# A change to a kernel

A Trainium2 kernel in Tile for eight cores. Each change is traced through the code before it is run; then its result is given, and at the end why.

## The inputs

From the reference program:

~~~python
kernel_name = 'mk_metaformer_d1_conv_nchw384_0df0a3'
~~~

The reference program's inputs, by name, type and shape, before any split over the cores:

~~~text
x: bfloat16 [8, 384, 32, 32]
L0_conv_qkv_w: bfloat16 [384, 1152]
L0_conv_qkv_b: bfloat16 [1152]
L0_conv_proj_w: bfloat16 [384, 384]
L0_conv_proj_b: bfloat16 [384]
L0_conv_mlp_w1: bfloat16 [2, 192]
L0_conv_mlp_b1: bfloat16 [192]
L0_conv_mlp_w2: bfloat16 [192, 8]
L0_conv_mlp_b2: bfloat16 [8]
L0_ffn_W1: bfloat16 [1536, 384]
L0_ffn_b1: bfloat16 [1536]
L0_ffn_W2: bfloat16 [384, 1536]
L0_ffn_b2: bfloat16 [384]
~~~

## The kernel

This version passes the check below.

~~~python
from contextlib import ExitStack
import ml_dtypes
import numpy as np
import concourse.bass as bass
from concourse import mybir
from concourse.libnrt import PhysicalAddress, get_dma_mask_from_physical, logical_to_physical_core_id
F = mybir.dt.float32
B = mybir.dt.bfloat16
ACT = mybir.ActivationFunctionType
ALU = mybir.AluOpType
AX = mybir.AxisListType
ET = mybir.EngineType
LIM = 127.99999
SHIFT = 60.0
SC = 48.0 ** -0.5
def input_shard_spec():
    return {"x": (("core_a", "core_b", "hbm"), None, None, None)}
def fl(ap):
    return ap.rearrange("p a b -> p (a b)")
def _consts():
    u, cc = np.meshgrid(31.0 - np.arange(63), 31.0 - np.arange(64), indexing="ij")
    rel = np.stack([u.reshape(-1), cc.reshape(-1), np.full(4032, 31.0)]).astype(ml_dtypes.bfloat16)
    return rel
def _group_masks():
    p, m = np.arange(128)[:, None], np.arange(12)[None]
    row = m * 128 + p
    m1 = np.stack([(row // 307 == g) / (307.0 * 384.0) for g in range(5)], 1)
    m2 = np.stack([(row[:, :3] // 76 == g) / (76.0 * 1536.0) for g in range(5)], 1)
    return np.concatenate([m1.reshape(128, 60), m2.reshape(128, 15)], 1).astype(np.float32)
def kernel(tc, ins, outs):
    nc = tc.nc
    x = ins["x"]
    qkv_w, qkv_b = ins["L0_conv_qkv_w"], ins["L0_conv_qkv_b"]
    proj_w, proj_b = ins["L0_conv_proj_w"], ins["L0_conv_proj_b"]
    mw1, mb1, mw2 = ins["L0_conv_mlp_w1"], ins["L0_conv_mlp_b1"], ins["L0_conv_mlp_w2"]
    W1, b1, W2, b2 = ins["L0_ffn_W1"], ins["L0_ffn_b1"], ins["L0_ffn_W2"], ins["L0_ffn_b2"]
    egrid = nc.dram_tensor("egrid", [8, 4032], B)
    bgrid = nc.dram_tensor("bgrid", [8, 4032], F)
    reld = nc.inline_tensor(_consts(), "reltab")
    idd = nc.inline_tensor(np.eye(128, dtype=np.float32), "ident")
    idbd = nc.inline_tensor(np.eye(128).astype(ml_dtypes.bfloat16), "identb")
    gmd = nc.inline_tensor(_group_masks(), "gmasks")
    pid = nc.sync.partition_id()
    with tc.sbuf_pool(name="c", bufs=1) as c, tc.sbuf_pool(name="w", bufs=2) as w, \
            tc.psum_pool(name="s", bufs=3) as psS, tc.psum_pool(name="pv", bufs=1) as psV, \
            tc.psum_pool(name="mi", bufs=1) as psM, ExitStack() as st:
        early = st.enter_context(ExitStack())
        ep = early.enter_context(tc.sbuf_pool(name="early", bufs=1))
        ms = st.enter_context(tc.manual_schedule(
            engines={ET.PE, ET.Activation, ET.DVE, ET.Pool, ET.SP}))
        ones = c.tile([128, 128], B, name="ones")
        nc.vector.memset(ones[:], 1.0)
        warm = c.tile([128, 512], B, name="warm")
        nc.vector.memset(warm[:], 1.0)
        rel = ep.tile([128, 4032], B, name="rel")
        w1s = c.tile([128, 192], B, name="w1s")
        for g in range(2):
            nc.sync.dma_start(out=w1s[32 * g:32 * g + 2], in_=mw1[:, :])
            nc.sync.dma_start(out=w1s[32 * g + 2:32 * g + 3], in_=mb1[:].unsqueeze(0))
            nc.gpsimd.dma_start(out=rel[32 * g:32 * g + 3], in_=reld[:, :])
        xt = c.tile([128, 3, 1024], B, name="xt")
        xv = x[0].rearrange("(k p) h w -> p k (h w)", p=128)
        for n in range(2):
            nc.scalar.dma_start(out=xt[:, :, n * 512:(n + 1) * 512], in_=xv[:, :, n * 512:(n + 1) * 512])
        nc.scalar.preload_act_table_set("gelu_and_others")
        idb = c.tile([128, 128], B, name="idb")
        nc.sync.dma_start(out=idb[:], in_=idbd[:, :])
        w2b = c.tile([128, 3, 8], B, name="w2b")
        nc.vector.memset(w2b[:], 0.0)
        wraw = c.tile([128, 3, 1152], B, name="wraw")
        nc.sync.dma_start(out=wraw[:], in_=qkv_w[:, :].rearrange("(k p) n -> p k n", p=128))
        nc.sync.dma_start(out=w2b[:, 0], in_=mw2[0:128, :])
        nc.sync.dma_start(out=w2b[0:64, 1], in_=mw2[128:192, :])
        nc.sync.dma_start(out=w2b[64:128, 2], in_=mw2[128:192, :])
        bqb = c.tile([128, 8], B, name="bqb")
        nc.vector.memset(bqb[:], 0.0)
        for hh in range(2):
            nc.sync.dma_start(
                out=bqb[hh * 64:hh * 64 + 48, 0:4],
                in_=qkv_b[0:384].rearrange("(j e d) -> e d j", e=2, d=48)[hh])
        idf = c.tile([128, 128], F, name="idf")
        nc.sync.dma_start(out=idf[:], in_=idd[:, :])
        w1t = c.tile([128, 3, 1536], B, name="w1t")
        nc.sync.dma_start_transpose(out=w1t[:], in_=W1[:, :])
        w2t = c.tile([128, 12, 384], B, name="w2t")
        nc.sync.dma_start_transpose(out=w2t[:], in_=W2[:, :])
        for hh in range(2):
            nc.sync.dma_start(
                out=bqb[hh * 64:hh * 64 + 48, 4:8],
                in_=qkv_b[768:1152].rearrange("(j e d) -> e d j", e=2, d=48)[hh])
        small = c.tile([128, 18], B, name="small")
        nc.sync.dma_start(out=small[:, 0:3], in_=proj_b[:].rearrange("(k p) -> p k", p=128))
        nc.sync.dma_start(out=small[:, 3:6], in_=b2[:].rearrange("(k p) -> p k", p=128))
        nc.sync.dma_start(out=small[:, 6:18], in_=b1[:].rearrange("(k p) -> p k", p=128))
        gmk = c.tile([128, 75], F, name="gmk")
        nc.sync.dma_start(out=gmk[:], in_=gmd[:, :])
        b2r = c.tile([1, 384], B, name="b2r")
        nc.sync.dma_start(out=b2r[:], in_=b2[:].unsqueeze(0))
        b1r = c.tile([1, 128], B, name="b1r")
        nc.sync.dma_start(out=b1r[:], in_=b1[1408:1536].unsqueeze(0))
        onesf = c.tile([128, 128], F, name="onesf")
        nc.vector.memset(onesf[:], 1.0)
        mhalf = c.tile([128, 4], F, name="mhalf")
        nc.vector.memset(mhalf[:], -0.5)
        w2f = c.tile([128, 3, 32], F, name="w2f")
        nc.vector.memset(w2f[:], 0.0)
        qT = [c.tile([128, 1024], B, name=f"qT{j}") for j in range(4)]
        kT = [c.tile([128, 1024], B, name=f"kT{j}") for j in range(4)]
        vs = [c.tile([128, 8, 2, 64], B, name=f"vs{j}") for j in range(4)]
        wqk = [c.tile([128, 3, 2, 2, 64], B, name=f"wqk{j}") for j in range(4)]
        for j in range(4):
            nc.vector.memset(wqk[j][:, :, :, :, 48:64], 0.0)
            nc.vector.memset(vs[j][:, :, :, 48:64], 1.0)
        wp = c.tile([128, 4, 384], B, name="wp")
        nc.gpsimd.memset(wp[:], 0.0)
        xn = c.tile([128, 3, 1024], B, name="xn", tag="xn")
        hidA = ep.tile([128, 4, 1008], F, name="hidA")
        hidB = ep.tile([128, 2, 1008], F, name="hidB")
        def warmup(ap, n):
            for _ in range(n):
                nc.tensor.matmul(ap, lhsT=ones[:], rhs=warm[:], start=True, stop=True)
        def relmm(i, pre):
            ps = psS.tile([128, 2, 512], F, name="ps", tag="s")
            warmup(ps[:, 0], pre)
            for e in range(1 if i < 4 else 2):
                for m in range(2):
                    g = slice(32 * m, 32 * m + 3)
                    if i < 4:
                        o = i * 1008 + m * 504
                        nc.tensor.matmul(ps[:, m, 0:504], lhsT=w1s[g, 0:128], rhs=rel[g, o:o + 504],
                                         start=True, stop=True)
                    else:
                        o = (2 * e + i - 4) * 1008 + m * 504
                        nc.tensor.matmul(ps[64 * e:64 * e + 64, m, 0:504], lhsT=w1s[g, 128:192],
                                         rhs=rel[g, o:o + 504], start=True, stop=True, skip_group_check=True)
            dst = hidA[:, i] if i < 4 else hidB[:, i - 4]
            nc.scalar.activation(dst.rearrange("p (m f) -> p m f", m=2), ps[:, :, 0:504], ACT.Gelu, scale=1.0 / 31.0)
        gp = []
        def gridmm(kc):
            for m in range(2):
                for q in range(4):
                    hid = hidA[:, q] if kc == 0 else hidB[:, q % 2]
                    nc.tensor.matmul(gp[m][32 * q:32 * q + 32, 0:504], lhsT=w2f[:, 0 if kc == 0 else 1 + q // 2],
                                     rhs=hid[:, m * 504:m * 504 + 504],
                                     start=(kc == 0), stop=(kc == 1), skip_group_check=True)
        def ln_sq(src, n):
            sq = w.tile([128, 3, 512], B, name="sq", tag="sq")
            sl = slice(n * 512, (n + 1) * 512)
            nc.vector.tensor_tensor(sq[:], src[:, :, sl], src[:, :, sl], op=ALU.mult)
            return sq
        def ln_sum(src, n, sq, pool, tag):
            ps = pool.tile([128, 512], F, name="lns", tag=tag)
            for i in range(4):
                for k in range(3):
                    o = n * 512 + i * 128
                    nc.tensor.matmul(ps[:, i:i + 1], lhsT=src[:, k, o:o + 128], rhs=ones[:, 0:1],
                                     start=(k == 0), stop=(k == 2), skip_group_check=True)
            for i in range(4):
                for k in range(3):
                    nc.tensor.matmul(ps[:, 4 + i:5 + i], lhsT=sq[:, k, i * 128:(i + 1) * 128], rhs=ones[:, 0:1],
                                     start=(k == 0), stop=(k == 2), skip_group_check=True)
            return ps
        def ln_small(ps, eps):
            s8 = w.tile([128, 8], F, name="s8", tag="s8")
            nc.vector.tensor_scalar(s8[:], ps[:, 0:8], 1.0 / 384.0, None, op0=ALU.mult)
            hl = w.tile([128, 12], B, name="hl", tag="hl")
            m2 = w.tile([128, 4], F, name="m2", tag="m2")
            nc.vector.tensor_tensor(m2[:], s8[:, 0:4], s8[:, 0:4], op=ALU.mult)
            var = w.tile([128, 4], F, name="var", tag="var")
            nc.vector.tensor_tensor(var[:], s8[:, 4:8], m2[:], op=ALU.subtract)
            nc.vector.tensor_scalar(var[:], var[:], 0.0, eps, op0=ALU.max, op1=ALU.add)
            nc.gpsimd.tensor_tensor(hl[:, 8:12], var[:], mhalf[:], op=ALU.pow)
            nc.vector.tensor_copy(hl[:, 0:4], s8[:, 0:4])
            nc.vector.tensor_tensor(hl[:, 4:8], s8[:, 0:4], hl[:, 0:4], op=ALU.subtract)
            return hl
        def bcol(ap):
            return ap.broadcast_to([128, 128])
        def ln_bm(hl, mb):
            for i in range(4):
                o = mb[:, i * 128:(i + 1) * 128]
                nc.tensor.matmul(o, lhsT=bcol(hl[:, i:i + 1]), rhs=idb[:], start=True, stop=False, skip_group_check=True)
                nc.tensor.matmul(o, lhsT=bcol(hl[:, 4 + i:5 + i]), rhs=idb[:], start=False, stop=True, skip_group_check=True)
        def ln_br(hl, rb):
            for i in range(4):
                nc.tensor.matmul(rb[:, i * 128:(i + 1) * 128], lhsT=bcol(hl[:, 8 + i:9 + i]), rhs=idb[:],
                                 start=True, stop=True, skip_group_check=True)
        def ln_d(src, n, mb):
            d = w.tile([128, 3, 512], B, name="d", tag="d")
            nc.vector.tensor_tensor(d[:], src[:, :, n * 512:(n + 1) * 512], mb.unsqueeze(1).broadcast_to([128, 3, 512]),
                                    op=ALU.subtract)
            return d
        def ln_r(rb, act):
            rs = w.tile([128, 512], B, name="rs", tag="rs")
            if act:
                nc.scalar.activation(rs[:], rb, ACT.Copy)
            else:
                nc.vector.tensor_copy(rs[:], rb)
            return rs
        def ln_m(dst, n, d, rs):
            nc.vector.tensor_tensor(dst[:, :, n * 512:(n + 1) * 512], d[:], rs[:].unsqueeze(1).broadcast_to([128, 3, 512]),
                                    op=ALU.mult)
        def wpad(j):
            for t in range(2):
                nc.gpsimd.tensor_copy(wqk[j][:, :, t, :, 0:48],
                                      wraw[:, :, t * 384 + j * 96:t * 384 + j * 96 + 96].rearrange("p k (e d) -> p k e d", e=2))
        def rev(n):
            hi = 1023 - n * 512
            lo = hi - 512
            return slice(hi, lo if lo >= 0 else None, -1)
        def qk_mm(j, t, n, ps):
            for k in range(3):
                nc.tensor.matmul(ps, lhsT=fl(wqk[j][:, k, t]), rhs=xn[:, k, n * 512:(n + 1) * 512],
                                 start=(k == 0), stop=(k == 2))
        wps = psM.tile([128, 512], F, name="wps", tag="mi")
        warmup(wps[:], 8)
        bqf = c.tile([128, 4], F, name="bqf")
        sq0 = ln_sq(xt, 0)
        sq1 = ln_sq(xt, 1)
        relmm(0, 0)
        relmm(1, 2)
        relmm(2, 2)
        st0 = ln_sum(xt, 0, sq0, psM, "mi")
        hl0 = ln_small(st0, 1e-6)
        relmm(3, 2)
        st1 = ln_sum(xt, 1, sq1, psV, "pv")
        hl1 = ln_small(st1, 1e-6)
        nc.vector.tensor_copy(w2f[:, :, 0:8], w2b[:])
        nc.vector.tensor_copy(bqf[:], bqb[:, 0:4])
        mb0 = psS.tile([128, 2, 512], F, name="mb0", tag="s")
        warmup(mb0[:, 0], 2)
        ln_bm(hl0, mb0[:, 0])
        ln_br(hl0, mb0[:, 1])
        d0 = ln_d(xt, 0, mb0[:, 0])
        rs0 = ln_r(mb0[:, 1], True)
        ln_m(xn, 0, d0, rs0)
        relmm(4, 2)
        relmm(5, 2)
        wpad(0)
        gp.append(psV.tile([128, 512], F, name="gp0", tag="pv"))
        gp.append(psM.tile([128, 512], F, name="gp1", tag="mi"))
        gridmm(0)
        mb1 = psS.tile([128, 2, 512], F, name="mb1", tag="s")
        ln_bm(hl1, mb1[:, 0])
        ln_br(hl1, mb1[:, 1])
        d1 = ln_d(xt, 1, mb1[:, 0])
        rs1 = ln_r(mb1[:, 1], True)
        ln_m(xn, 1, d1, rs1)
        nc.scalar.preload_act_table_set("natural_log_exp_and_others")
        gridmm(1)
        kq0 = psS.tile([128, 2, 512], F, name="kq0", tag="s")
        warmup(kq0[:, 0], 1)
        qk_mm(0, 1, 0, kq0[:, 0])
        qk_mm(0, 0, 0, kq0[:, 1])
        nc.scalar.activation(kT[0][:, 0:512], kq0[:, 0], ACT.Copy)
        nc.scalar.activation(qT[0][:, rev(0)], kq0[:, 1], ACT.Identity, bias=bqf[:, 0:1])
        gm = c.tile([128, 2], F, name="gm")
        for m in range(2):
            nc.vector.tensor_reduce(gm[:, m:m + 1], gp[m][:, 0:504], AX.X, ALU.max)
        nc.vector.tensor_tensor(gm[:, 0:1], gm[:, 0:1], gm[:, 1:2], op=ALU.max)
        for j in range(1, 4):
            wpad(j)
        smf = c.tile([128, 18], F, name="smf")
        pbf, b2f, b1f = smf[:, 0:3], smf[:, 3:6], smf[:, 6:18]
        for hh in range(2):
            nc.sync.dma_start(
                out=wp[hh * 64:hh * 64 + 48],
                in_=proj_w[:, :].rearrange("(j e d) n -> e d j n", e=2, d=48)[hh])
        early.close()
        att = st.enter_context(ExitStack())
        ptp = att.enter_context(tc.sbuf_pool(name="pt", bufs=20, reuse_waits="tile"))
        ea = att.enter_context(tc.sbuf_pool(name="ea", bufs=1, reuse_waits="tile"))
        E = [ea.tile([128, 2, 63, 32], B, name=f"E{j}") for j in range(4)]
        gr = c.tile([1, 32], F, name="gr")
        gz = c.tile([128, 1], F, name="gz")
        gr4 = c.tile([1, 4, 32], F, name="gr4")
        nbias = c.tile([128, 1], F, name="nbias")
        eg = c.tile([128, 2, 504], B, name="eg")
        def gmax():
            tp = psS.tile([128, 2, 512], F, name="tp", tag="s")
            nc.tensor.transpose(tp[0:1, 0, 0:128], gm[:, 0:1], idf[:])
            nc.vector.tensor_reduce(gr[:], tp[0:1, 0, 0:128].rearrange("p (q h) -> p h q", q=4), AX.X, ALU.max)
            nc.vector.tensor_copy(gr4[:], gr[:].unsqueeze(1).broadcast_to([1, 4, 32]))
            nc.tensor.matmul(tp[:, 1, 0:1], lhsT=fl(gr4[:]), rhs=onesf[0:1, 0:1], start=True, stop=True)
            nc.vector.tensor_scalar(nbias[:], tp[:, 1, 0:1], -1.0, SHIFT, op0=ALU.mult, op1=ALU.add)
            nc.vector.tensor_copy(gz[:], gp[1][:, 503:504])
        def egrid_exp():
            for m in range(2):
                nc.scalar.activation(eg[:, m], gp[m][:, 0:504], ACT.Exp, bias=nbias[:, 0:1])
            for q in range(4):
                (nc.sync if q % 2 else nc.gpsimd).dma_start(out=egrid[:, q * 1008:(q + 1) * 1008],
                                                            in_=fl(eg[32 * q:32 * q + 8]))
            for lo, hi in ((16, 32), (32, 60), (0, 16)):
                for e in range(2):
                    for a in range(4):
                        (nc.gpsimd if lo == 16 and e else nc.sync).dma_start(
                            out=E[0][32 * a:32 * a + 32, e, lo:hi],
                            in_=bass.AP(tensor=egrid, offset=e * 4032 + (a + lo) * 64,
                                        ap=[[1, 32], [64, hi - lo], [1, 32]]))
            for j in range(1, 4):
                for a in range(4):
                    nc.sync.dma_start(
                        out=E[j][32 * a:32 * a + 32].rearrange("p e r w -> p (e r) w")[:, 0:123],
                        in_=bass.AP(tensor=egrid, offset=2 * j * 4032 + a * 64, ap=[[1, 32], [64, 123], [1, 32]]))
        def kq1():
            ps = psS.tile([128, 2, 512], F, name="kq1", tag="s")
            qk_mm(0, 1, 1, ps[:, 0])
            qk_mm(0, 0, 1, ps[:, 1])
            nc.vector.tensor_copy(kT[0][:, 512:1024], ps[:, 0])
            nc.vector.tensor_scalar(qT[0][:, rev(1)], ps[:, 1], bqf[:, 0:1], None, op0=ALU.add)
        def mi_tile(pv):
            if pv:
                return psV.tile([128, 512], F, name="mip", tag="pv")
            return psM.tile([128, 512], F, name="mim", tag="mi")
        def q_proj(j, n, pv=False):
            ps = mi_tile(pv)
            qk_mm(j, 0, n, ps[:])
            return lambda: nc.vector.tensor_scalar(qT[j][:, rev(n)], ps[:], bqf[:, j:j + 1], None, op0=ALU.add)
        def k_proj(j, n, pv=False):
            ps = mi_tile(pv)
            qk_mm(j, 1, n, ps[:])
            return lambda: nc.vector.tensor_copy(kT[j][:, n * 512:(n + 1) * 512], ps[:])
        def v_proj(j, n, pv=False):
            ps = mi_tile(pv)
            for i in range(4):
                kt = 4 * n + i
                for k in range(3):
                    nc.tensor.matmul(ps[:, i * 96:(i + 1) * 96], lhsT=xn[:, k, kt * 128:(kt + 1) * 128],
                                     rhs=wraw[:, k, 768 + j * 96:864 + j * 96], start=(k == 0), stop=(k == 2),
                                     skip_group_check=True)
            return lambda: nc.vector.tensor_copy(vs[j][:, 4 * n:4 * n + 4, :, 0:48],
                                                 ps[:, 0:384].rearrange("p (t e d) -> p t e d", t=4, e=2))
        oT = [c.tile([128, 1024], B, name=f"oT{j}") for j in range(4)]
        def norm_a(j, n, pv):
            ou = w.tile([128, 512], B, name="ou", tag="ou")
            nc.vector.tensor_copy(ou[:], pv[:])
            return ou
        def norm_b(ou, mi=False):
            lp = mi_tile(not mi)
            for q in range(4):
                nc.tensor.matmul(lp[:, 2 * q:2 * q + 2], lhsT=ou[:, q * 128:(q + 1) * 128], rhs=sel[:],
                                 start=True, stop=True, skip_group_check=True)
            return lp
        def norm_c(lp):
            lr = w.tile([128, 8], F, name="lr", tag="lr")
            nc.vector.reciprocal(lr[:], lp[:, 0:8])
            lb = w.tile([128, 8], B, name="lb", tag="lb")
            nc.vector.tensor_copy(lb[:], lr[:])
            return lb
        def norm_d(lb, mi=False):
            rb = mi_tile(not mi)
            for q in range(4):
                for hh in range(2):
                    nc.tensor.matmul(rb[64 * hh:64 * hh + 64, q * 128:(q + 1) * 128],
                                     lhsT=lb[:, 2 * q + hh:2 * q + hh + 1].broadcast_to([128, 64]), rhs=idb[:],
                                     start=True, stop=True, skip_group_check=True)
            return rb
        def norm_e(j, n, rb, ou):
            nc.vector.tensor_tensor(oT[j][:, rev(1 - n)], rb[:], ou[:], op=ALU.mult)
        nq = c.tile([128, 4, 2], F, name="nq")
        nqf = c.tile([128, 2], F, name="nqf")
        chk = c.tile([1, 8], F, name="chk")
        flag = c.tile([1, 1], mybir.dt.int32, name="flag")
        def norms_sq(j):
            sqs = []
            for i, src in enumerate((qT[j], kT[j])):
                sq = w.tile([128, 1024], B, name=f"nsq{i}", tag=f"nsq{i}")
                nc.vector.tensor_tensor(sq[:], src[:], src[:], op=ALU.mult)
                sqs.append(sq)
            nsq[j] = sqs
        def norms_mm(j, pv=False):
            ps = mi_tile(pv)
            for i, sq in enumerate(nsq.pop(j)):
                for b in range(8):
                    o = 16 * i + 2 * b
                    nc.tensor.matmul(ps[:, o:o + 2], lhsT=sq[:, b * 128:(b + 1) * 128], rhs=hsel[:],
                                     start=True, stop=True, skip_group_check=True)
            return lambda: nc.vector.tensor_reduce(nq[:, j], ps[:, 0:32].rearrange("p (i f) -> p i f", i=2), AX.X, ALU.max)
        nsq = {}
        def check_a(pv=False):
            nc.vector.tensor_reduce(nqf[:], nq[:].rearrange("p j i -> p i j"), AX.X, ALU.max)
            ps = mi_tile(pv)
            nc.tensor.transpose(ps[0:1, 0:128], nqf[:, 0:1], idf[:])
            nc.tensor.transpose(ps[0:1, 128:256], nqf[:, 1:2], idf[:])
            nc.tensor.transpose(ps[0:1, 256:384], gz[:], idf[:])
            def ev():
                nc.vector.tensor_reduce(chk[:, 0:2], ps[0:1, 0:256].rearrange("p (i f) -> p i f", i=2), AX.X, ALU.max)
                dd = c.tile([1, 8], F, name="dd")
                nc.vector.tensor_tensor(dd[:], gr[:, 0:8], ps[0:1, 288:296], op=ALU.subtract)
                nc.vector.tensor_reduce(chk[:, 2:3], dd[:], AX.X, ALU.max)
                nc.vector.tensor_scalar(chk[:, 3:4], chk[:, 0:1], chk[:, 1:2], SC * SC, op0=ALU.mult, op1=ALU.mult)
                nc.vector.tensor_scalar(chk[:, 2:3], chk[:, 2:3], -1.0, SHIFT + 71.0, op0=ALU.mult, op1=ALU.add)
                nc.vector.tensor_scalar(chk[:, 2:3], chk[:, 2:3], 0.0, None, op0=ALU.max)
                nc.vector.tensor_tensor(chk[:, 4:5], chk[:, 2:3], chk[:, 2:3], op=ALU.mult)
                nc.vector.tensor_scalar(chk[:, 5:6], chk[:, 3:4], 4.0, chk[:, 4:5], op0=ALU.mult, op1=ALU.subtract)
                nc.vector.tensor_scalar(chk[:, 6:7], chk[:, 3:4], -400.0, chk[:, 5:6], op0=ALU.add, op1=ALU.max)
                nc.vector.tensor_scalar(chk[:, 7:8], chk[:, 6:7], 0.0, None, op0=ALU.is_gt)
                nc.vector.tensor_copy(flag[:], chk[:, 7:8])
            return ev
        def check_load():
            flagv.append(nc.values_load(flag[:], engines=(ET.PE, ET.Activation, ET.DVE, ET.Pool, ET.SP), min_val=0, max_val=1))
        flagv = []
        nm1 = c.tile([128, 5], F, name="nm1")
        nm2 = c.tile([128, 5], F, name="nm2")
        gms = c.tile([128, 75], F, name="gms")
        def bin_sums(pv=False):
            ps = mi_tile(pv)
            for m in range(12):
                for k in range(3):
                    nc.tensor.matmul(ps[:, m:m + 1], lhsT=w1t[:, k, m * 128:(m + 1) * 128], rhs=ones[:, 0:1],
                                     start=(k == 0), stop=(k == 2), skip_group_check=True)
            for m in range(3):
                for k in range(12):
                    nc.tensor.matmul(ps[:, 12 + m:13 + m], lhsT=w2t[:, k, m * 128:(m + 1) * 128], rhs=ones[:, 0:1],
                                     start=(k == 0), stop=(k == 11), skip_group_check=True)
            def ev():
                for o, n in ((0, 12), (12, 3)):
                    v = slice(5 * o, 5 * (o + n))
                    nc.vector.tensor_tensor(gms[:, v].rearrange("p (g m) -> p g m", g=5),
                                            gmk[:, v].rearrange("p (g m) -> p g m", g=5),
                                            ps[:, o:o + n].unsqueeze(1).broadcast_to([128, 5, n]), op=ALU.mult)
            return ev
        def bin_means(pv=False):
            ps = mi_tile(pv)
            nc.tensor.matmul(ps[:, 0:75], lhsT=onesf[:], rhs=gms[:], start=True, stop=True)
            def ev():
                nc.vector.tensor_reduce(nm1[:], ps[:, 0:60].rearrange("p (g m) -> p g m", g=5), AX.X, ALU.add)
                nc.vector.tensor_reduce(nm2[:], ps[:, 60:75].rearrange("p (g m) -> p g m", g=5), AX.X, ALU.add)
            return ev
        def bin_apply(wt, g, gs, nm):
            v = wt[:, :, g * gs:(g + 1) * gs]
            nc.vector.tensor_scalar(v, v, nm[:, g:g + 1], 1e30, op0=ALU.subtract, op1=ALU.mult)
            nc.vector.tensor_scalar(v, v, 1.0, -1.0, op0=ALU.min, op1=ALU.max)
        def vbias(pv=False):
            ps = mi_tile(pv)
            for m in range(3):
                for j in range(4):
                    nc.tensor.matmul(ps[:, m:m + 1], lhsT=wp[:, j, m * 128:(m + 1) * 128], rhs=bqb[:, 4 + j:5 + j],
                                     start=(j == 0), stop=(j == 3), skip_group_check=True)
            def ev():
                nc.vector.tensor_copy(smf[:], small[:])
                nc.vector.tensor_tensor(pbf, pbf, ps[:, 0:3], op=ALU.add)
            return ev
        t = c.tile([128, 3, 1024], B, name="t")
        tn = c.tile([128, 3, 1024], B, name="tn", tag="xn")
        def proj(n, m):
            ps = psS.tile([128, 512], F, name="psp", tag="s")
            sl = slice(n * 512, (n + 1) * 512)
            nc.tensor.matmul(ps[:], lhsT=idb[:], rhs=xt[:, m, sl], start=True, stop=False)
            for j in range(4):
                nc.tensor.matmul(ps[:], lhsT=wp[:, j, m * 128:(m + 1) * 128], rhs=oT[j][:, sl],
                                 start=False, stop=(j == 3))
            nc.scalar.activation(t[:, m, sl], ps[:], ACT.Identity, bias=pbf[:, m:m + 1])
        def proj_sq(n, m):
            sl = slice(n * 512, (n + 1) * 512)
            if n not in sq2:
                sq2[n] = w.tile([128, 3, 512], B, name="sq", tag="sq")
            nc.vector.tensor_tensor(sq2[n][:, m], t[:, m, sl], t[:, m, sl], op=ALU.mult)
        l2, sq2 = {}, {}
        def ln2_a(n):
            st_ = ln_sum(t, n, sq2[n], psM, "mi")
            l2[n] = ln_small(st_, 1e-5)
        def ln2_b(n):
            mb = psS.tile([128, 2, 512], F, name="mb2", tag="s")
            ln_bm(l2[n], mb[:, 0])
            ln_br(l2[n], mb[:, 1])
            d = ln_d(t, n, mb[:, 0])
            rs = ln_r(mb[:, 1], True)
            ln_m(tn, n, d, rs)
        def exact_attention():
            Ef = [E[j][:].rearrange("p e r w -> p (e r w)").bitcast(F) for j in range(4)]
            relx = E[0][:].rearrange("p e r w -> p (e r w)")
            hA = Ef[1][:, 0:1008]
            bgs = Ef[1][:, 1008:2016].rearrange("p (m f) -> p m f", m=2)
            sb = Ef[0][:, 0:1024]
            pe_ = Ef[1][:, 0:1024]
            st_ = w.tile([128, 8], F, name="lr", tag="lr")
            gx = [psV.tile([128, 512], F, name="gx0", tag="pv"), psM.tile([128, 512], F, name="gx1", tag="mi")]
            nc.sync.dma_start(out=relx[0:3], in_=reld[:, :])
            for q in range(4):
                for half in range(2):
                    ch = 128 if half == 0 else 64
                    ps = psS.tile([128, 2, 512], F, name="psx", tag="s")
                    for m in range(2):
                        o = q * 1008 + m * 504
                        nc.tensor.matmul(ps[0:ch, m, 0:504], lhsT=w1s[0:3, half * 128:half * 128 + ch],
                                         rhs=relx[0:3, o:o + 504], start=True, stop=True)
                    nc.scalar.activation(hA[0:ch].rearrange("p (m f) -> p m f", m=2), ps[0:ch, :, 0:504], ACT.Gelu,
                                         scale=1.0 / 31.0)
                    for m in range(2):
                        nc.tensor.matmul(gx[m][32 * q:32 * q + 32, 0:504], lhsT=w2f[0:ch, half],
                                         rhs=hA[0:ch, m * 504:m * 504 + 504], start=(half == 0), stop=(half == 1),
                                         skip_group_check=True)
            for m in range(2):
                nc.vector.tensor_copy(bgs[:, m], gx[m][:, 0:504])
            for q in range(4):
                nc.sync.dma_start(out=bgrid[:, q * 1008:(q + 1) * 1008], in_=fl(bgs[32 * q:32 * q + 8]))
            nc.scalar.preload_act_table_set("natural_log_exp_and_others")
            for h in range(8):
                j, hh = h // 2, h % 2
                r = slice(64 * hh, 64 * hh + 64)
                bw = Ef[2 + h % 2][:, 0:1920].rearrange("p (r w) -> p r w", w=32)
                for a in range(4):
                    nc.sync.dma_start(out=bw[32 * a:32 * a + 32],
                                      in_=bass.AP(tensor=bgrid, offset=h * 4032 + a * 64, ap=[[1, 32], [64, 60], [1, 32]]))
                for qb in range(8):
                    ps = psS.tile([128, 2, 512], F, name="psx", tag="s")
                    for m in range(2):
                        nc.tensor.matmul(ps[:, m], lhsT=qT[j][r, qb * 128:(qb + 1) * 128],
                                         rhs=kT[j][r, m * 512:(m + 1) * 512], start=True, stop=True)
                    nc.vector.scalar_tensor_tensor(sb, in0=fl(ps[:]), scalar=SC, in1=fl(bw[:, 4 * qb:4 * qb + 32]),
                                                   op0=ALU.mult, op1=ALU.add)
                    nc.vector.tensor_reduce(st_[:, 0:1], sb, AX.X, ALU.max)
                    nc.vector.tensor_scalar(st_[:, 1:2], st_[:, 0:1], -1.0, None, op0=ALU.mult)
                    nc.scalar.activation(pe_, sb, ACT.Exp, bias=st_[:, 1:2])
                    nc.vector.tensor_reduce(st_[:, 2:3], pe_, AX.X, ALU.add)
                    nc.vector.reciprocal(st_[:, 3:4], st_[:, 2:3])
                    nc.vector.tensor_scalar(pe_, pe_, st_[:, 3:4], None, op0=ALU.mult)
                    pt_ = psS.tile([128, 2, 512], F, name="ptx", tag="s")
                    for kt in range(8):
                        nc.tensor.transpose(fl(pt_[:])[:, kt * 128:(kt + 1) * 128], pe_[:, kt * 128:(kt + 1) * 128], idf[:])
                    pb = ptp.tile([128, 2, 512], B, name="p")
                    nc.scalar.activation(fl(pb[:]), fl(pt_[:]), ACT.Copy)
                    po = psV.tile([128, 512], F, name="pox", tag="pv")
                    for kt in range(8):
                        nc.tensor.matmul(po[r, 0:128], lhsT=vs[j][:, kt, hh], rhs=fl(pb[:])[:, kt * 128:(kt + 1) * 128], start=(kt == 0), stop=(kt == 7))
                    hi = 1023 - 128 * qb
                    nc.vector.tensor_copy(oT[j][r, hi:(hi - 128 if hi >= 128 else None):-1], po[r, 0:128])
        units = [(j, n, kt) for j in range(4) for n in range(2) for kt in range(8)]
        N = len(units)
        C = N // 2
        fill, dve = {}, {}
        def at(step, f, *a):
            fill.setdefault(step, []).append((f, a))
        def dv(step, f, *a):
            dve.setdefault(step, []).append((f, a))
        at(0, bin_sums)
        at(1, bin_means)
        at(1, v_proj, 0, 0, True)
        at(2, v_proj, 0, 1)
        at(2, q_proj, 1, 0, True)
        at(3, k_proj, 1, 0)
        at(3, k_proj, 1, 1, True)
        at(4, v_proj, 1, 0)
        at(4, v_proj, 1, 1, True)
        at(5, q_proj, 1, 1)
        for j in (2, 3):
            b0 = 8 * (j - 1)
            for i, (f, n) in enumerate(((q_proj, 0), (k_proj, 0), (k_proj, 1), (v_proj, 0), (v_proj, 1), (q_proj, 1))):
                at(b0 + i, f, j, n)
        at(22, vbias)
        for j, (c0, c1) in enumerate(((8, 23), (11, 24), (24, 25), (25, 26))):
            dv(c0, norms_sq, j)
            at(c1, norms_mm, j)
        at(28, check_a)
        dv(30, check_load)
        for g in range(5):
            dv((3, 3, 4, 4, 5)[g], bin_apply, w1t, g, 307, nm1)
            dv((9, 10, 12, 14, 18)[g], bin_apply, w2t, g, 76, nm2)
        stile, ptile, pvt = {}, {}, {}
        def qk(i):
            j, n, kt = units[i]
            s = psS.tile([128, 2, 512], F, name="s", tag="s")
            qo = 512 * (1 - n)
            for hh in range(2):
                r = slice(64 * hh, 64 * hh + 64)
                nc.tensor.matmul(s[:, hh], lhsT=kT[j][r, kt * 128:(kt + 1) * 128], rhs=qT[j][r, qo:qo + 512],
                                 start=True, stop=True)
            stile[i] = s
        def soft(i):
            p = ptp.tile([128, 2, 512], B, name="p")
            nc.scalar.activation(p[:], stile.pop(i)[:], ACT.Exp, scale=SC)
            ptile[i] = p
        def mult(i):
            j, n, kt = units[i]
            p = ptile[i]
            ro = 4 * kt + 16 * (1 - n)
            ew = E[j][:, :, ro:ro + 16].rearrange("p e a b -> p e (a b)")
            (nc.gpsimd if i % 8 in ((0, 2, 5) if i >= 16 else (0, 4)) and i < N - 5 else nc.vector).tensor_tensor(p[:], p[:], ew, op=ALU.mult)
        def pvm(i):
            j, n, kt = units[i]
            if kt == 0 and (j, n) not in pvt:
                pvt[j, n] = psV.tile([128, 512], F, name="pv", tag="pv")
            pv = pvt[j, n]
            p = ptile.pop(i)
            for hh in range(2):
                nc.tensor.matmul(pv[64 * hh:64 * hh + 64, :], lhsT=vs[j][:, kt, hh], rhs=p[:, hh],
                                 start=(kt == 0), stop=(kt == 7), skip_group_check=True)
        qk(0)
        qk(1)
        gmax()
        nc.vector.memset(w1t[:, :, 1535:1536], 0.0)
        nc.vector.memset(w2t[:, :, 380:384], 0.0)
        hsel = c.tile([128, 2], B, name="hsel")
        nc.vector.memset(hsel[:], 0.0)
        nc.vector.memset(hsel[0:64, 0:1], 1.0)
        nc.vector.memset(hsel[64:128, 1:2], 1.0)
        sel = c.tile([128, 2], B, name="sel")
        nc.vector.tensor_copy(sel[:, 0:1], idf[:, 48:49])
        nc.vector.tensor_copy(sel[:, 1:2], idf[:, 112:113])
        MS = 4
        evs, nstate = [], None
        nmul = npv = 0
        mulcy = {}
        cy = 0
        while cy < C or npv < N - 8 or nstate:
            if cy < C:
                soft(2 * cy)
                if cy == 0:
                    egrid_exp()
                soft(2 * cy + 1)
                if cy == 0:
                    kq1()
                if cy + 1 < C:
                    qk(2 * cy + 2)
                    qk(2 * cy + 3)
            step = nstate[0] if nstate else 0
            if step == 1:
                nstate[3] = norm_a(nstate[1], nstate[2], pvt.pop((nstate[1], nstate[2])))
            elif step == 2:
                lb = norm_c(nstate[4])
                rb = norm_d(lb)
            for f in evs:
                f()
            evs = []
            for f, a in dve.pop(cy, []):
                f(*a)
            todo = []
            if cy >= MS:
                cap = min(N, 2 * cy)
                todo = list(range(nmul, min(cap, nmul + 4)))
            for i in todo[:1]:
                mult(i)
                mulcy[i] = cy
            if step == 2:
                norm_e(nstate[1], nstate[2], rb, nstate[3])
            for i in todo[1:]:
                mult(i)
                mulcy[i] = cy
            nmul += len(todo)
            fs = fill.pop(cy, [])
            for f, a in fs:
                evs.append(f(*a))
            if step == 1:
                nstate[4] = norm_b(nstate[3])
                nstate[0] = 2
            else:
                done = None
                if step == 2:
                    done = nstate
                    nstate = None
                if npv < N - 8 and npv + 3 in mulcy and mulcy[npv + 3] < cy - 1 + (2 if cy >= C else 0):
                    for i in range(npv, npv + 4):
                        pvm(i)
                    npv += 4
                    j, n, kt = units[npv - 1]
                    if kt == 7 and (j, n) != (3, 0):
                        nstate = [1, j, n, None, None]
            cy += 1
        ou0 = norm_a(3, 0, pvt.pop((3, 0)))
        for i in range(nmul, N):
            mult(i)
        sq2[0] = w.tile([128, 3, 512], B, name="sq", tag="sq")
        with tc.If(flagv[0] > 0) as cmp_:
            exact_attention()
            for m in range(3):
                proj(0, m)
                proj_sq(0, m)
        with cmp_.Else():
            pvt[3, 1] = psM.tile([128, 512], F, name="pv31", tag="mi")
            for i in range(npv, npv + 4):
                pvm(i)
            lp0 = norm_b(ou0)
            lb0 = norm_c(lp0)
            for i in range(npv + 4, N - 2):
                pvm(i)
            rb0 = norm_d(lb0)
            norm_e(3, 0, rb0, ou0)
            for i in range(N - 2, N):
                pvm(i)
            ou = norm_a(3, 1, pvt.pop((3, 1)))
            proj(0, 0)
            lb = norm_c(norm_b(ou))
            proj(0, 1)
            proj_sq(0, 0)
            rb = norm_d(lb)
            norm_e(3, 1, rb, ou)
            proj(0, 2)
            proj_sq(0, 1)
            proj_sq(0, 2)
        att.close()
        proj(1, 0)
        ln2_a(0)
        proj(1, 1)
        proj(1, 2)
        ln2_b(0)
        for m in range(3):
            proj_sq(1, m)
        ln2_a(1)
        lt = st.enter_context(tc.sbuf_pool(name="late", bufs=1, reuse_waits="tile"))
        def gscale(mx, tp, tag):
            mx1 = c.tile([128, 1], F, name="mx1" + tag)
            nc.vector.tensor_reduce(mx1[:], mx[:], AX.X, ALU.max)
            nc.tensor.matmul(tp, lhsT=mx1[:, 0:1].broadcast_to([128, 128]), rhs=idf[:], start=True, stop=True)
            g = c.tile([128, 4], F, name="g" + tag)
            nc.vector.tensor_reduce(g[:, 0:1], tp, AX.X, ALU.max)
            nc.vector.tensor_scalar(g[:, 1:2], g[:, 0:1], 1e-5, 1.0 / 128.0, op0=ALU.add, op1=ALU.mult)
            nc.vector.reciprocal(g[:, 2:3], g[:, 1:2])
            return g[:, 2:3]
        y = lt.tile([128, 12, 1024], B, name="y")
        mx = c.tile([128, 24], F, name="mx")
        def ffn1(n, m, i):
            pool, tag = ((psS, "s"), (psS, "s"), (psS, "s"), (psV, "pv"))[i % 4]
            sl = slice(n * 512, (n + 1) * 512)
            ps = pool.tile([128, 512], F, name="psf", tag=tag)
            last = i == 23
            if last:
                nc.tensor.matmul(ps[:], lhsT=b1r[0:1, :], rhs=warm[0:1, :], start=True, stop=False)
            for k in range(3):
                nc.tensor.matmul(ps[:], lhsT=w1t[:, k, m * 128:(m + 1) * 128], rhs=tn[:, k, sl],
                                 start=(k == 0 and not last), stop=(k == 2))
            if last:
                nc.scalar.activation(y[:, m, sl], ps[:], ACT.Copy)
            else:
                nc.scalar.activation(y[:, m, sl], ps[:], ACT.Identity, bias=b1f[:, m:m + 1])
            nc.vector.tensor_reduce(mx[:, 12 * n + m:12 * n + m + 1], ps[:] if last else y[:, m, sl], AX.X, ALU.max, apply_absolute_value=True)
        for m in range(2):
            ffn1(0, m, m)
        ln2_b(1)
        ev57 = lt.tile([128, 3, 3072], B, name="ev57")
        def sends(cc, items):
            for arm in tc.SwitchCoreId([ET.Pool], n=512):
                r = arm.logical % 8
                def phys(q):
                    return logical_to_physical_core_id(arm.logical - r + q, arm.node_id_4, trn_type="TRN2")
                dst = phys(0)
                pa = PhysicalAddress.from_phys(dst)
                total = {}
                if all(q != r for q, *_ in items):
                    cc.wait_entry_barrier(synchronizes=[items[0][1]])
                for q, d_ap, s_ap, k in items:
                    mask = get_dma_mask_from_physical(phys(q), dst)
                    total.setdefault(k, [0, []])
                    total[k][0] += bin(mask).count("1")
                    total[k][1].append(d_ap)
                    if q == r:
                        cc.remote_dma(d_ap, s_ap, remote_sem=cc.sems[k], pid=pa.pnc, routing_id=pa.rid,
                                      dma_engine_mask=mask)
                if r == 0:
                    for k, (n, aps) in total.items():
                        cc.wait_inc(cc.sems[k], n, acquire=aps)
        ev = [lt.tile([128, 5, 512], B, name=f"ev{i}") for i in range(6)]
        cc = st.enter_context(tc.collective(replica_groups=[list(range(8))],
                                            shared_outs=[ev57[:]] + [e[:] for e in ev], sems=7))
        sends(cc, [(5 + r, ev57[:, r], fl(t[:]), 6) for r in range(3)])
        for k in tc.Switch({ET.SP: pid}, 8):
            if k == 0:
                for r in range(3):
                    nc.sync.dma_start(out=outs[0][5 + r].rearrange("(k p) h w -> p k (h w)", p=128),
                                      in_=ev57[:, r].rearrange("p (k f) -> p k f", k=3))
        for i in range(2, 24):
            ffn1(i // 12, i % 12, i)
        nc.scalar.preload_act_table_set("gelu_and_others")
        accs = [psS.tile([128, 2, 512], F, name=f"acc{o}", tag="s") for o in range(2)]
        acc = [accs[0][:, 0], accs[0][:, 1], accs[1][:, 0], accs[1][:, 1],
               psV.tile([128, 512], F, name="acc2", tag="pv")[:], psM.tile([128, 512], F, name="acc3", tag="mi")[:]]
        gt = psS.tile([128, 2, 512], F, name="gt", tag="s")
        warmup(acc[4], 4)
        warmup(acc[5], 4)
        s1 = gscale(mx, gt[:, 0, 0:128], "1")
        warmup(gt[:, 1], 12)
        for i in range(6):
            nc.tensor.matmul(acc[i], lhsT=b2r[0:1, (i // 2) * 128:(i // 2 + 1) * 128], rhs=warm[0:1, :], start=True, stop=False)
        def ffn2(m, o, n):
            nc.tensor.matmul(acc[2 * o + n], lhsT=w2t[:, m, o * 128:(o + 1) * 128], rhs=y[:, m, n * 512:(n + 1) * 512],
                             start=False, stop=(m == 11))
        for m in range(12):
            for sl in ((slice(0, 512), slice(512, 1024)) if m == 0 else (slice(0, 1024),)):
                nc.scalar.activation(y[:, m, sl], y[:, m, sl], ACT.Gelu, scale=s1)
                nc.vector.tensor_scalar(y[:, m, sl], y[:, m, sl], LIM, None, op0=ALU.min)
            if m < 6:
                for n in range(2):
                    for o in range(3):
                        ffn2(m, o, n)
        pieces = [(o, n) for o in range(3) for n in range(2)]
        z = [lt.tile([128, 512], F, name=f"z{i}") for i in range(6)]
        ob = [lt.tile([128, 512], B, name=f"ob{i}") for i in range(6)]
        mz = c.tile([128, 6], F, name="mz")
        def zev(i):
            nc.scalar.activation(z[i][:], acc[i], ACT.Copy)
            nc.vector.tensor_reduce(mz[:, i:i + 1], acc[i], AX.X, ALU.max, apply_absolute_value=True)
        for i, (o, n) in enumerate(pieces):
            for m in range(6, 12):
                ffn2(m, o, n)
            if i in (1, 3):
                zev(i - 1)
            if i in (1, 3, 4, 5):
                zev(i)
        s2 = gscale(mz, gt[:, 0, 128:256], "2")
        for i, (o, n) in enumerate(pieces):
            nc.vector.tensor_scalar(z[i][:], z[i][:], s2, LIM, op0=ALU.mult, op1=ALU.min)
            nc.vector.scalar_tensor_tensor(ob[i][:], in0=z[i][:], scalar=-LIM, in1=t[:, o, n * 512:(n + 1) * 512],
                                           op0=ALU.max, op1=ALU.add)
        for grp in ((0, 1), (2, 3), (4, 5)):
            sends(cc, [(r, ev[i][:, r], ob[i][:], i) for i in grp for r in range(5)])
        for k in tc.Switch({ET.SP: pid}, 8):
            if k == 0:
                for i, (o, n) in enumerate(pieces):
                    nc.sync.dma_start(
                        out=outs[0][0:5, o * 128:(o + 1) * 128].rearrange(
                            "r p h w -> p r (h w)")[:, :, n * 512:(n + 1) * 512],
                        in_=ev[i][:])
~~~

## The check

Each version is built for the chip and then run in the instruction-level simulator with its race detector on. The run must end, and the outputs must be finite and agree with the reference within bounds. A version can fail by a data race, a semaphore race, a deadlock, NaN or inf, wrong values, a read of memory that it has not written, or a refusal by the build. The simulator fills memory that was never written with NaN and refuses most reads of bytes that still belong to an earlier tile. Tile gives a tile its slot at its first write; tiles of one tag take their slots in the order in which the code first writes them, while other ready work may be reordered; a deadlock over slots is found when the kernel is built.

## Change 1, to the kernel above

~~~diff
--- before.py
+++ after.py
@@ -331,7 +331,7 @@
                                                  ps[:, 0:384].rearrange("p (t e d) -> p t e d", t=4, e=2))
         oT = [c.tile([128, 1024], B, name=f"oT{j}") for j in range(4)]
         def norm_a(j, n, pv):
-            ou = w.tile([128, 512], B, name="ou", tag="ou")
+            ou = w.tile([128, 512], B, name="ou", tag=f"ou{(2 * j + n) % 2}")
             nc.vector.tensor_copy(ou[:], pv[:])
             return ou
         def norm_b(ou, mi=False):
@@ -543,19 +543,18 @@
         at(4, v_proj, 1, 0)
         at(4, v_proj, 1, 1, True)
         at(5, q_proj, 1, 1)
+        queue = []
         for j in (2, 3):
-            b0 = 8 * (j - 1)
-            for i, (f, n) in enumerate(((q_proj, 0), (k_proj, 0), (k_proj, 1), (v_proj, 0), (v_proj, 1), (q_proj, 1))):
-                at(b0 + i, f, j, n)
-        at(22, vbias)
-        for j, (c0, c1) in enumerate(((8, 23), (11, 24), (24, 25), (25, 26))):
+            for dl, f, n in ((-1, q_proj, 0), (-1, k_proj, 0), (1, k_proj, 1), (3, q_proj, 1), (3, v_proj, 0), (4, v_proj, 1)):
+                queue.append((8 * j + dl, 8 * j - 10, f, (j, n)))
+        queue.append((28, 16, vbias, ()))
+        for j, (c0, c1) in enumerate(((21, 23), (22, 24), (24, 26), (25, 27))):
             dv(c0, norms_sq, j)
-            at(c1, norms_mm, j)
-        at(28, check_a)
-        dv(30, check_load)
+            queue.append((c1 + 1, c1, norms_mm, (j,)))
+        queue.append((29, 28, check_a, ()))
         for g in range(5):
-            dv((3, 3, 4, 4, 5)[g], bin_apply, w1t, g, 307, nm1)
-            dv((9, 10, 12, 14, 18)[g], bin_apply, w2t, g, 76, nm2)
+            dv(2, bin_apply, w1t, g, 307, nm1)
+            dv((16, 17, 18, 19, 20)[g], bin_apply, w2t, g, 76, nm2)
         stile, ptile, pvt = {}, {}, {}
         def qk(i):
             j, n, kt = units[i]
@@ -597,12 +596,18 @@
         sel = c.tile([128, 2], B, name="sel")
         nc.vector.tensor_copy(sel[:, 0:1], idf[:, 48:49])
         nc.vector.tensor_copy(sel[:, 1:2], idf[:, 112:113])
-        MS = 4
-        evs, nstate = [], None
+        MS = 3
+        evs, normq, half = [], [], None
         nmul = npv = 0
         mulcy = {}
         cy = 0
-        while cy < C or npv < N - 8 or nstate:
+        def norm1(j, n, ou):
+            lp = norm_b(ou, True)
+            return lambda: normq.append((cy + 1, norm2, (j, n, ou, norm_c(lp))))
+        def norm2(j, n, ou, lb):
+            rb = norm_d(lb, True)
+            return lambda: norm_e(j, n, rb, ou)
+        while cy < C or npv < N - 8 or normq or evs or half or queue:
             if cy < C:
                 soft(2 * cy)
                 if cy == 0:
@@ -613,49 +618,38 @@
                 if cy + 1 < C:
                     qk(2 * cy + 2)
                     qk(2 * cy + 3)
-            step = nstate[0] if nstate else 0
-            if step == 1:
-                nstate[3] = norm_a(nstate[1], nstate[2], pvt.pop((nstate[1], nstate[2])))
-            elif step == 2:
-                lb = norm_c(nstate[4])
-                rb = norm_d(lb)
+            if half:
+                normq.append((cy + (1 if cy < C else 0), norm1, half + (norm_a(*half, pvt.pop(half)),)))
+                half = None
             for f in evs:
                 f()
             evs = []
             for f, a in dve.pop(cy, []):
                 f(*a)
-            todo = []
-            if cy >= MS:
-                cap = min(N, 2 * cy)
-                todo = list(range(nmul, min(cap, nmul + 4)))
-            for i in todo[:1]:
-                mult(i)
-                mulcy[i] = cy
-            if step == 2:
-                norm_e(nstate[1], nstate[2], rb, nstate[3])
-            for i in todo[1:]:
+            todo = list(range(nmul, min(N, 2 * cy, nmul + 4))) if cy >= MS else []
+            for i in todo:
                 mult(i)
                 mulcy[i] = cy
             nmul += len(todo)
-            fs = fill.pop(cy, [])
-            for f, a in fs:
+            for f, a in fill.pop(cy, []):
                 evs.append(f(*a))
-            if step == 1:
-                nstate[4] = norm_b(nstate[3])
-                nstate[0] = 2
-            else:
-                done = None
-                if step == 2:
-                    done = nstate
-                    nstate = None
-                if npv < N - 8 and npv + 3 in mulcy and mulcy[npv + 3] < cy - 1 + (2 if cy >= C else 0):
-                    for i in range(npv, npv + 4):
-                        pvm(i)
-                    npv += 4
-                    j, n, kt = units[npv - 1]
-                    if kt == 7 and (j, n) != (3, 0):
-                        nstate = [1, j, n, None, None]
+            if not evs:
+                ready = sorted((q for q in queue if q[1] <= cy), key=lambda q: q[0])
+                if normq and normq[0][0] <= cy and not (ready and ready[0][0] <= cy + 1):
+                    _, f, a = normq.pop(0)
+                    evs.append(f(*a))
+                elif ready:
+                    queue.remove(ready[0])
+                    evs.append(ready[0][2](*ready[0][3]))
+            if npv < N - 8 and npv + 3 in mulcy and mulcy[npv + 3] < cy - 1 + (2 if cy >= C else 0):
+                for i in range(npv, npv + 4):
+                    pvm(i)
+                npv += 4
+                j, n, kt = units[npv - 1]
+                if kt == 7 and (j, n) != (3, 0):
+                    half = (j, n)
             cy += 1
+        check_load()
         ou0 = norm_a(3, 0, pvt.pop((3, 0)))
         for i in range(nmul, N):
             mult(i)
@@ -669,8 +663,7 @@
             pvt[3, 1] = psM.tile([128, 512], F, name="pv31", tag="mi")
             for i in range(npv, npv + 4):
                 pvm(i)
-            lp0 = norm_b(ou0)
-            lb0 = norm_c(lp0)
+            lb0 = norm_c(norm_b(ou0))
             for i in range(npv + 4, N - 2):
                 pvm(i)
             rb0 = norm_d(lb0)
@@ -783,7 +776,7 @@
                         ffn2(m, o, n)
         pieces = [(o, n) for o in range(3) for n in range(2)]
         z = [lt.tile([128, 512], F, name=f"z{i}") for i in range(6)]
-        ob = [lt.tile([128, 512], B, name=f"ob{i}") for i in range(6)]
+        ob = [tn[:, o, n * 512:(n + 1) * 512] for o, n in pieces]
         mz = c.tile([128, 6], F, name="mz")
         def zev(i):
             nc.scalar.activation(z[i][:], acc[i], ACT.Copy)
@@ -798,10 +791,10 @@
         s2 = gscale(mz, gt[:, 0, 128:256], "2")
         for i, (o, n) in enumerate(pieces):
             nc.vector.tensor_scalar(z[i][:], z[i][:], s2, LIM, op0=ALU.mult, op1=ALU.min)
-            nc.vector.scalar_tensor_tensor(ob[i][:], in0=z[i][:], scalar=-LIM, in1=t[:, o, n * 512:(n + 1) * 512],
+            nc.vector.scalar_tensor_tensor(ob[i], in0=z[i][:], scalar=-LIM, in1=t[:, o, n * 512:(n + 1) * 512],
                                            op0=ALU.max, op1=ALU.add)
         for grp in ((0, 1), (2, 3), (4, 5)):
-            sends(cc, [(r, ev[i][:, r], ob[i][:], i) for i in grp for r in range(5)])
+            sends(cc, [(r, ev[i][:, r], ob[i], i) for i in grp for r in range(5)])
         for k in tc.Switch({ET.SP: pid}, 8):
             if k == 0:
                 for i, (o, n) in enumerate(pieces):
~~~

### Trace

1. The hunks, in the diff's order.
- `norm_a`: tag `"ou"` becomes `ou0`/`ou1`, chosen by `(2*j+n)%2`, which is n. Pool `w`, bufs 2.
- Fill tables: the projections for j=2,3, `vbias`, `norms_mm` and `check_a` move from fixed steps into `queue` entries (deadline, first cycle, function, arguments). `norms_sq` moves to cycles 21, 22, 24, 25. `bin_apply` on w1t moves to 2 and on w2t to 16..20.
- Loop head: `MS` 4→3. The `norm1`/`norm2` closures use PSUM tag `mi` (`mi=True`) instead of `pv`.
- Loop body: `half`, `normq`, and at most one dynamic filler per cycle. `check_load()` moves after the loop.
- Else branch: `norm_c(norm_b(ou0))` is inlined only.
- Tail: the `ob` pieces become slices of `tn`.

2. Multiplication timing. N=64 and C=32. At cy=3, `range(0, min(64, 6, 4))` gives 0..3; cy=4 gives 4..7; cy=5 gives 8,9; after that two per cycle. So mulcy[3]=3, mulcy[7]=4, mulcy[11]=6, mulcy[15]=8. Could `mult` outrun `soft`? The cap is 2·cy, and `soft(2*cy+1)` is already emitted, so every `ptile[i]` exists.

3. PV timing, from `mulcy[npv + 3] < cy - 1`. Group 0 (units 0..3) runs at cy=5, group 1 at cy=6, group 2 at 8, and group k at 2k+4 from there on. Do the 20 `p` slots suffice? At cy=5, 12 tiles have been allocated and none freed; at the top of cy=14, 30 have been allocated and 16 freed. The peak is 14 (cy=7 has 16 allocated and 8 freed), so this closes.

4. Does the first `pv` tile collide with the early `pv=True` fills? `v_proj(1,1,True)` is emitted at cy=4 and its eviction is in `evs` at cy=5, before the `pvm` at the end of cy=5. Closed. `half` is set at cycles 6, 10, 14, 18, 22, 26 for (0,0)...(2,1). `norm_a` reads `pv` at the top of the next cycle, ahead of that cycle's `pvm`. Closed.

5. `mi` has one slot. Dynamic filling is guarded by `if not evs`, and each returned closure runs at the next cycle's `for f in evs`. One `mi` tile is therefore live at a time, and its reader precedes the next first write. No slot cycle appears.

6. Does each queued projection finish before its readers? A filler picked at cy is evicted to SBUF in cy+1, after that cycle's `qk(2*cy+2)`. Simulation from cy=6, when the j=2 entries open (8·2−10=6):
- 6: q(2,0); 7: k(2,0); 8: norm1(0,0), since the test `17 <= 9` fails; 9: k(2,1); 10: norm2; 11: q(2,1); 12: norm1(0,1); 13: v(2,0); 14: norm2; 15: v(2,1).

qk(32) is emitted at cy=15; q(2,0) is evicted at 7 and k(2,0) at 8. k(2,1), evicted at 10, precedes qk(36) at 17. q(2,1), evicted at 12, precedes qk(40) at 19. The j=2 work closes.

7. Continuing, with the j=3 entries open from 8·3−10=14, deadlines 23, 23, 25, 27, 27, 28:
- 16: norm1(1,0); 17: q(3,0); 18: norm2 (23 ≤ 19 is false); 19: k(3,0); 20: norm1(1,1); 21: k(3,1); 22: norm2 (27 ≤ 23 is false).
- 23: norm1(2,0) is stamped 24, so it is not ready. The earliest queue deadline is `norms_mm(0)`, 24, ahead of q(3,1) at 27. `norms_mm(0)` runs.
- 24: `norms_mm(1)` opens with deadline 25, and 25 ≤ 25 is true, so it beats the norm.
- 25: the earliest open deadline is 27. 27 ≤ 26 is false, so norm1(2,0) runs.
- 26: q(3,1), first among the deadline-27 entries in the stable sort. Its eviction runs in `evs` at cy=27.

8. Who reads `qT[3][:, 0:512]` before cycle 27? That half is written by `qT[j][:, rev(n)]` with n=1, since `rev(1)` covers columns 511 down to 0. `norms_sq` reads `for i, src in enumerate((qT[j], kT[j]))` with `src[:]`, all 1024 columns. `dv(c0, norms_sq, j)` for j=3 has c0=25. At cy=25 the VectorE multiply is emitted two cycles before the only writer of the lower half.

Is there another writer? `qT` tiles get no memset; only `wqk`, `vs` and others do. The `qT[0]` activations and `kq1` touch j=0 only. q(3,0), evicted at 18, fills 512..1023. kT[3] is complete at 22. The lower half of qT[3] is therefore unwritten when read.

9. Could the framework delay the read until the write? Dependencies come from earlier accesses in traced order, and DVE is under `manual_schedule`. The later eviction is also on VectorE, so it becomes a write after the read. The Trainium skill's ScalarE/VectorE queue is strict FIFO (its PSUM page), so the multiply stays ahead. The read is not rescued.

10. A second reader confirms the shortage. Unit 56 is (3,1,0), and `qk(2 * cy + 2)` is 56 at cy=27. It reads `qT[3][r, 0:512]` and stands before `for f in evs` in that cycle. qk(56) and qk(57) also precede the eviction, so they too read unwritten columns.

11. Could those bytes have belonged to another tile? `qT3` has its own tag in pool `c`, bufs 1, opened before the early pools, so the bytes were simply never written and hold the NaN fill.

12. Remaining places. w1t's `bin_apply` at 2 follows the `nm1`/`nm2` reduce, which is in `evs` of cycle 2 because `bin_means` is filled at 1. Closed. `nsq0`/`nsq1` have two slots: the third pair at 24 follows `norms_mm(0)` at 23, and the fourth at 25 follows `norms_mm(1)` at 24. Closed. `check_a` runs at 32, after `norms_mm(3)` at 31, and its eviction at 33 precedes `check_load()`. Closed.

13. The `ou` split adds 2 KiB per partition during attention. `ob` removes 6 KiB from the late pool, and its slices of `tn` are bf16 [128, 512], the same shape and dtype. `tn`'s readers, the `ffn1` matmuls, precede the final writes, and the sends read `tn` after them. Nothing here comes earlier than step 8.

14. Forecast: the schedule is fixed when the kernel is traced, so the fault is certain. `norms_sq(3)` at cycle 25 reads `qT[3][:, 0:512]` before `q_proj(3,1)` has written it, and `qk(56)` at cycle 27 does the same. The first cause is a read of memory never written.

Verdict before the run: it reads memory that it has not written, or goes out of bounds (chance of passing: 4 in 100).

### Result

The version read memory that it had not written, or went out of bounds.

~~~text
concourse.bass_interp.WorkerFailure: Worker process crashed during simulation: 1 (exit code 1), 2 (exit code 1), 3 (exit code 1), 4 (exit code 1), 5 (exit code 1), 6 (exit code 1), 7 (exit code 1), 8 (exit code 1)
Worker 1 raised RuntimeError: Attempt to read data for sbuf tensor qT3_172 (id: 28) accessed memory that's partially uninitialized
(The other workers' errors are in this exception's `raised`, and on stderr.)
~~~

## Trying a fix

Step 8 found it; step 10 names the second reader. The message's `qT3_172` is `qT[3]`, half-written at cycle 25. `q_proj(3,1)` needs deadline 25, so it runs at 24; that moves `norms_mm(1)` to 25, so `norms_sq(3)` is moved to 26, behind the reader of the `nsq` pair whose slots it takes.

~~~diff
--- before.py
+++ after.py
@@ -546,8 +546,8 @@
         queue = []
         for j in (2, 3):
-            for dl, f, n in ((-1, q_proj, 0), (-1, k_proj, 0), (1, k_proj, 1), (3, q_proj, 1), (3, v_proj, 0), (4, v_proj, 1)):
+            for dl, f, n in ((-1, q_proj, 0), (-1, k_proj, 0), (1, k_proj, 1), (1, q_proj, 1), (3, v_proj, 0), (4, v_proj, 1)):
                 queue.append((8 * j + dl, 8 * j - 10, f, (j, n)))
         queue.append((28, 16, vbias, ()))
-        for j, (c0, c1) in enumerate(((21, 23), (22, 24), (24, 26), (25, 27))):
+        for j, (c0, c1) in enumerate(((21, 23), (22, 24), (24, 26), (26, 27))):
             dv(c0, norms_sq, j)
             queue.append((c1 + 1, c1, norms_mm, (j,)))
~~~

`q_proj(3,1)` is evicted at 25, before `norms_sq(3)` at 26 and `qk(56)` at 27. `v_proj(3,0)` runs at 26 and `v_proj(3,1)` at 28, ahead of their PV groups at 28 and 30. The norms of (2,0) and (2,1) slip to cycles 32 to 36, with two `ou` tags and free `mi` turns. `check_a` at 31 follows `norms_mm(3)` at 30. No space is added; a fault hidden in the tail remains the main risk. Chance of passing: 85 in 100.

The patched version passed the check.

The run confirms that the patched version passes; it was not run on a chip. The patch cures the fault: the write now precedes both readers. "needs deadline 25" is too strong: with deadline 26, `norms_mm(1)` stays at 24, `q_proj(3,1)` runs at 25 and its eviction at 26 still precedes `norms_sq(3)` at 26 and `qk(56)`. The patch gives up one cycle for `norms_sq(3)`, and `norm1(2,0)` falls from 25 to 32. That count is by hand, not run, and neither changed line was tested alone.

## Why change 1 failed

The deciding rule, from the message and the code: a reader emitted before the only writer gets unwritten bytes, because dependencies follow emission order only. In the original kernel `at(b0 + i, ...)` fixed q(3,1) at cycle 21, evicted at 22. By the code a chip would be harmed (not run): scores of units 56 and 57 and the check's maxima would come from stale bytes.

The trace in hindsight. Steps 7, 8 and 10 decided it. Step 3 is false in "at the top of cy=14, 30 have been allocated and 16 freed" and in "The peak is 14": groups 0 to 4 have run at cycles 5, 6, 8, 10 and 12, so 20 are freed and 10 live, and the peak is 12, at cycle 5. Its conclusion against 20 slots stands. The early read by `qk(56)` is also gone from the patched version, where the eviction is at 25.

To carry over. When fixed-cycle work is moved into a deadline queue, simulate the picks by hand and compare each producer's eviction cycle with every reader that stays at a fixed cycle, here `norms_sq` and `qk`.
